# Attention tail of the fused layer rescheduled: earlier transposes and projection, token rows summed early, channel-major Z, projection bias placed in PSUM by ScalarE

A Trainium2 kernel in raw Bass, reviewed for correctness before it was run.

## The reference

~~~python
import numpy as np
import jax
import jax.numpy as jnp
def _softmax(x, axis=-1):
    return jax.nn.softmax(x, axis=axis)
def _gelu(x):
    return jax.nn.gelu(x, approximate=True)
def _silu(x):
    return jax.nn.silu(x)
def _sigmoid(x):
    return jax.nn.sigmoid(x)
def _layernorm(x, axis=-1, eps=1e-05):
    m = jnp.mean(x, axis=axis, keepdims=True)
    v = jnp.var(x, axis=axis, keepdims=True)
    return (x - m) / jnp.sqrt(v + eps)
def _scatter_add(tgt, idx, src, axis=0):
    return tgt.at[idx].add(src)
def _segment_sum(src, seg, n):
    return jax.ops.segment_sum(src, seg, n)
kernel_name = 'mk_prb_d1_jaxref_r8_3d8673'
def setup_inputs(seed: int=0):
    np.random.seed(seed)
    _w = jnp.asarray
    def _L0_attn_setup():
        import jax, jax.numpy as jnp
        import numpy as np
        from jax import lax
        SPLIT = 8
        DIM = 16
        EPS = 1e-05
        def _branch(q, k, v, cw, cb, H_sp, W_sp, Hg, Wg):
            B, N, C = q.shape
            hd = C
            scale = hd ** (-0.5)
            wsz = H_sp * W_sp
            nh, nw = (Hg // H_sp, Wg // W_sp)
            def part(t):
                t = t.reshape(B, nh, H_sp, nw, W_sp, C).transpose(0, 1, 3, 2, 4, 5)
                return t.reshape(-1, wsz, 1, hd).transpose(0, 2, 1, 3)
            vimg = v.reshape(B, nh, H_sp, nw, W_sp, C).transpose(0, 1, 3, 5, 2, 4)
            vimg = vimg.reshape(-1, C, H_sp, W_sp)
            lepe = lax.conv_general_dilated(vimg, cw, (1, 1), [(1, 1), (1, 1)], dimension_numbers=('NCHW', 'OIHW', 'NCHW'), feature_group_count=C)
            lepe = lepe + cb[None, :, None, None]
            lepe = lepe.reshape(-1, 1, hd, wsz).transpose(0, 1, 3, 2)
            vw = vimg.reshape(-1, 1, hd, wsz).transpose(0, 1, 3, 2)
            attn = jax.nn.softmax(part(q) * scale @ jnp.swapaxes(part(k), -1, -2), axis=-1)
            out = attn @ vw + lepe
            out = out.transpose(0, 2, 1, 3).reshape(B, nh, nw, H_sp, W_sp, C)
            out = out.transpose(0, 1, 3, 2, 4, 5).reshape(B, N, C)
            return out
        key = jax.random.key(seed)
        ks = jax.random.split(key, 8)
        B, H, W = (8, 256, 256)
        d = DIM
        h = d // 2
        return {'x': jax.random.normal(ks[0], (B, H, W), jnp.float32), 'qkv_w': jax.random.normal(ks[1], (d, 3 * d), jnp.float32) * d ** (-0.5), 'conv_w0': jax.random.normal(ks[2], (h, 1, 3, 3), jnp.float32) * 0.3, 'conv_b0': jax.random.normal(ks[3], (h,), jnp.float32) * 0.02, 'conv_w1': jax.random.normal(ks[4], (h, 1, 3, 3), jnp.float32) * 0.3, 'conv_b1': jax.random.normal(ks[5], (h,), jnp.float32) * 0.02, 'proj_w': jax.random.normal(ks[6], (d, d), jnp.float32) * d ** (-0.5), 'proj_b': jax.random.normal(ks[7], (d,), jnp.float32) * 0.02, 'ln_w': jnp.ones((d,), jnp.float32), 'ln_b': jnp.zeros((d,), jnp.float32)}
    _L0_attn_in = _L0_attn_setup()
    def _L0_ffn_setup():
        import jax, jax.numpy as jnp
        import numpy as np
        H = 256
        I = 176
        E = 16
        G = 4
        TOPK_GROUP = 2
        TOP_K = 6
        N_SHARED = 2
        SCALE_FACTOR = 2.5
        B, S = (2, 256)
        def _gate(hs_flat, gate_weight, bias):
            T = hs_flat.shape[0]
            logits = hs_flat @ gate_weight.T
            scores = jax.nn.sigmoid(logits)
            scores_for_choice = scores + bias[None, :]
            gs = scores_for_choice.reshape(T, G, E // G)
            group_scores = jnp.sum(jax.lax.top_k(gs, 2)[0], axis=-1)
            _, group_idx = jax.lax.top_k(group_scores, TOPK_GROUP)
            group_mask = jnp.zeros((T, G), scores.dtype).at[jnp.arange(T)[:, None], group_idx].set(1.0)
            score_mask = jnp.repeat(group_mask, E // G, axis=1)
            tmp_scores = jnp.where(score_mask > 0, scores_for_choice, 0.0)
            _, topk_idx = jax.lax.top_k(tmp_scores, TOP_K)
            topk_weight = jnp.take_along_axis(scores, topk_idx, axis=1)
            topk_weight = topk_weight / (jnp.sum(topk_weight, axis=-1, keepdims=True) + 1e-20)
            topk_weight = topk_weight * SCALE_FACTOR
            return (topk_idx, topk_weight)
        key = jax.random.key(seed)
        ks = jax.random.split(key, 8)
        scale = 0.01
        SI = I * N_SHARED
        return {'hidden_states': jax.random.normal(ks[0], (B, S, H), jnp.float32), 'gate_weight': jax.random.uniform(ks[1], (E, H), jnp.float32, -0.05, 0.05), 'e_score_correction_bias': jnp.zeros((E,), jnp.float32), 'gate_proj': jax.random.normal(ks[2], (E, I, H), jnp.float32) * scale, 'up_proj': jax.random.normal(ks[3], (E, I, H), jnp.float32) * scale, 'down_proj': jax.random.normal(ks[4], (E, H, I), jnp.float32) * scale, 'shared_gate_w': jax.random.normal(ks[5], (SI, H), jnp.float32) * scale, 'shared_up_w': jax.random.normal(ks[6], (SI, H), jnp.float32) * scale, 'shared_down_w': jax.random.normal(ks[7], (H, SI), jnp.float32) * scale}
    _L0_ffn_in = _L0_ffn_setup()
    _d = {'L0_attn_x': _L0_attn_in['x'], 'L0_attn_qkv_w': _L0_attn_in['qkv_w'], 'L0_attn_conv_w0': _L0_attn_in['conv_w0'], 'L0_attn_conv_b0': _L0_attn_in['conv_b0'], 'L0_attn_conv_w1': _L0_attn_in['conv_w1'], 'L0_attn_conv_b1': _L0_attn_in['conv_b1'], 'L0_attn_proj_w': _L0_attn_in['proj_w'], 'L0_attn_proj_b': _L0_attn_in['proj_b'], 'L0_attn_ln_w': _L0_attn_in['ln_w'], 'L0_attn_ln_b': _L0_attn_in['ln_b'], 'L0_ffn_gate_weight': _L0_ffn_in['gate_weight'], 'L0_ffn_e_score_correction_bias': _L0_ffn_in['e_score_correction_bias'], 'L0_ffn_gate_proj': _L0_ffn_in['gate_proj'], 'L0_ffn_up_proj': _L0_ffn_in['up_proj'], 'L0_ffn_down_proj': _L0_ffn_in['down_proj'], 'L0_ffn_shared_gate_w': _L0_ffn_in['shared_gate_w'], 'L0_ffn_shared_up_w': _L0_ffn_in['shared_up_w'], 'L0_ffn_shared_down_w': _L0_ffn_in['shared_down_w']}
    _x0 = _d['L0_attn_x']
    _d['L0_attn_x'] = jax.random.normal(jax.random.fold_in(jax.random.key(seed), 1), (2, 1024, 256), dtype=_x0.dtype)
    del _x0
    return _d
def reference(L0_attn_x, L0_attn_qkv_w, L0_attn_conv_w0, L0_attn_conv_b0, L0_attn_conv_w1, L0_attn_conv_b1, L0_attn_proj_w, L0_attn_proj_b, L0_attn_ln_w, L0_attn_ln_b, L0_ffn_gate_weight, L0_ffn_e_score_correction_bias, L0_ffn_gate_proj, L0_ffn_up_proj, L0_ffn_down_proj, L0_ffn_shared_gate_w, L0_ffn_shared_up_w, L0_ffn_shared_down_w):
    def _L0_attn_ref(x, qkv_w, conv_w0, conv_b0, conv_w1, conv_b1, proj_w, proj_b, ln_w, ln_b):
        import jax, jax.numpy as jnp
        import numpy as np
        from jax import lax
        SPLIT = 8
        DIM = 16
        EPS = 1e-05
        def _branch(q, k, v, cw, cb, H_sp, W_sp, Hg, Wg):
            B, N, C = q.shape
            hd = C
            scale = hd ** (-0.5)
            wsz = H_sp * W_sp
            nh, nw = (Hg // H_sp, Wg // W_sp)
            def part(t):
                t = t.reshape(B, nh, H_sp, nw, W_sp, C).transpose(0, 1, 3, 2, 4, 5)
                return t.reshape(-1, wsz, 1, hd).transpose(0, 2, 1, 3)
            vimg = v.reshape(B, nh, H_sp, nw, W_sp, C).transpose(0, 1, 3, 5, 2, 4)
            vimg = vimg.reshape(-1, C, H_sp, W_sp)
            lepe = lax.conv_general_dilated(vimg, cw, (1, 1), [(1, 1), (1, 1)], dimension_numbers=('NCHW', 'OIHW', 'NCHW'), feature_group_count=C)
            lepe = lepe + cb[None, :, None, None]
            lepe = lepe.reshape(-1, 1, hd, wsz).transpose(0, 1, 3, 2)
            vw = vimg.reshape(-1, 1, hd, wsz).transpose(0, 1, 3, 2)
            attn = jax.nn.softmax(part(q) * scale @ jnp.swapaxes(part(k), -1, -2), axis=-1)
            out = attn @ vw + lepe
            out = out.transpose(0, 2, 1, 3).reshape(B, nh, nw, H_sp, W_sp, C)
            out = out.transpose(0, 1, 3, 2, 4, 5).reshape(B, N, C)
            return out
        B, H, W = x.shape
        Hg, Wg = (H // 4, W // 4)
        C = DIM
        tok = x.reshape(B, H * W // C, C)
        qkv = (tok @ qkv_w).reshape(B, -1, 3, C)
        q, k, v = (qkv[:, :, 0], qkv[:, :, 1], qkv[:, :, 2])
        h = C // 2
        x1 = _branch(q[..., :h], k[..., :h], v[..., :h], conv_w0, conv_b0, 1, SPLIT, Hg, Wg)
        x2 = _branch(q[..., h:], k[..., h:], v[..., h:], conv_w1, conv_b1, SPLIT, 1, Hg, Wg)
        att = jnp.concatenate([x1, x2], axis=-1) @ proj_w + proj_b
        mu = att.mean(-1, keepdims=True)
        var = ((att - mu) ** 2).mean(-1, keepdims=True)
        normed = (att - mu) * lax.rsqrt(var + EPS) * ln_w + ln_b
        tok = tok + normed
        return jnp.transpose(tok, (0, 2, 1)).reshape(B, H, W)
    def _L0_ffn_ref(hidden_states, gate_weight, e_score_correction_bias, gate_proj, up_proj, down_proj, shared_gate_w, shared_up_w, shared_down_w):
        import jax, jax.numpy as jnp
        import numpy as np
        H = 256
        I = 176
        E = 16
        G = 4
        TOPK_GROUP = 2
        TOP_K = 6
        N_SHARED = 2
        SCALE_FACTOR = 2.5
        B, S = (2, 256)
        def _gate(hs_flat, gate_weight, bias):
            T = hs_flat.shape[0]
            logits = hs_flat @ gate_weight.T
            scores = jax.nn.sigmoid(logits)
            scores_for_choice = scores + bias[None, :]
            gs = scores_for_choice.reshape(T, G, E // G)
            group_scores = jnp.sum(jax.lax.top_k(gs, 2)[0], axis=-1)
            _, group_idx = jax.lax.top_k(group_scores, TOPK_GROUP)
            group_mask = jnp.zeros((T, G), scores.dtype).at[jnp.arange(T)[:, None], group_idx].set(1.0)
            score_mask = jnp.repeat(group_mask, E // G, axis=1)
            tmp_scores = jnp.where(score_mask > 0, scores_for_choice, 0.0)
            _, topk_idx = jax.lax.top_k(tmp_scores, TOP_K)
            topk_weight = jnp.take_along_axis(scores, topk_idx, axis=1)
            topk_weight = topk_weight / (jnp.sum(topk_weight, axis=-1, keepdims=True) + 1e-20)
            topk_weight = topk_weight * SCALE_FACTOR
            return (topk_idx, topk_weight)
        b, s, h = hidden_states.shape
        hs = hidden_states.reshape(-1, h)
        T = hs.shape[0]
        topk_idx, topk_weight = _gate(hs, gate_weight, e_score_correction_bias)
        comb = jnp.zeros((T, E), hs.dtype).at[jnp.arange(T)[:, None], topk_idx].add(topk_weight)
        out = jnp.zeros_like(hs)
        for e in range(E):
            g = hs @ gate_proj[e].T
            u = hs @ up_proj[e].T
            inter = jax.nn.silu(g) * u
            out = out + comb[:, e:e + 1] * (inter @ down_proj[e].T)
        y = out.reshape(b, s, h)
        sg = hidden_states @ shared_gate_w.T
        su = hidden_states @ shared_up_w.T
        shared_out = jax.nn.silu(sg) * su @ shared_down_w.T
        return y + shared_out
    x = L0_attn_x
    xn = _layernorm(x, axis=-1)
    x = x + _L0_attn_ref(xn, L0_attn_qkv_w, L0_attn_conv_w0, L0_attn_conv_b0, L0_attn_conv_w1, L0_attn_conv_b1, L0_attn_proj_w, L0_attn_proj_b, L0_attn_ln_w, L0_attn_ln_b) + _L0_ffn_ref(xn, L0_ffn_gate_weight, L0_ffn_e_score_correction_bias, L0_ffn_gate_proj, L0_ffn_up_proj, L0_ffn_down_proj, L0_ffn_shared_gate_w, L0_ffn_shared_up_w, L0_ffn_shared_down_w)
    return x
_drawn_inputs = setup_inputs
def setup_inputs(seed=0):
    import zlib
    import numpy as np
    out = dict(_drawn_inputs(seed))
    spreads = {'L0_attn_ln_w': (1.0, 0.2),
     'L0_attn_ln_b': (0.0, 0.1),
     'L0_ffn_e_score_correction_bias': (0.0, 0.8)}
    factors = {'L0_attn_conv_b1': 3.861,
     'L0_attn_proj_b': 2.912,
     'L0_ffn_gate_weight': 8.0,
     'L0_ffn_gate_proj': 8.0,
     'L0_ffn_up_proj': 8.0,
     'L0_ffn_down_proj': 8.0,
     'L0_ffn_shared_gate_w': 8.0,
     'L0_ffn_shared_up_w': 8.0,
     'L0_ffn_shared_down_w': 8.0,
     'L0_attn_conv_b0': 3.847}
    for name, (base, spread) in spreads.items():
        noise = np.random.default_rng([zlib.crc32(name.encode()), seed]).standard_normal(out[name].shape)
        drawn = base * np.exp(spread * noise) if base else spread * noise
        out[name] = jnp.asarray(drawn.astype(out[name].dtype))
    for name, factor in factors.items():
        out[name] = (out[name] * factor).astype(out[name].dtype)
    return out
~~~

## The kernel before

This version passed the check below.

Parts that the change does not touch are left out, as marked.

~~~python
from contextlib import ExitStack
import concourse.bass as bass
from concourse import mybir
F32 = mybir.dt.float32
F32R = mybir.dt.float32r
I32 = mybir.dt.int32
ALU = mybir.AluOpType
ACT = mybir.ActivationFunctionType
AX = mybir.AxisListType
P = 128
B = 2
ROWS = 1024
H = 256
KT = H // P
T = B * ROWS
C = 16
TOK = H // C
WIN = 8
HD = C // 2
NE = 16
TOP = 6
I = 176
HALF = I // 2
SI = 2 * I
NBLK = 4
BT = T // NBLK
TILES = BT // P
SHARED = -(-SI // P)
UNITS = SHARED * NBLK
UP = 2 * KT * P
WTILE = UP + H
LN_EPS = 1e-5
COMBO = 3 * HD * P
NT = T * TOP // P + NE - 1
RT = NT + 1
KEEP = 8
WHOLE_TILES = 4096 - P
REC = KT * 2 * I + 2 * H
XW = H + NE
RING = 7
LEAD = 4
LANES = 6
FLIGHT_AHEAD, FLIGHT = 2, 3
PAIRS = 22
PACED = 40
YRING = 4
WINDOW_OPS = (41, 39, 39, 39)
AHEAD = 11
SENT_BY = 32
MARKS = (4, 6, 9, 12, 14, 15, 16)
FLOORS = 3
PARTS = len(MARKS) + 1
READY = {0: MARKS[0] * TOP}
for _n, _mark in enumerate(MARKS[:FLOORS]):
    READY[_mark * TOP - NE + 1] = (MARKS[_n + 1] if _n + 1 < FLOORS else TOK) * TOP
ENDS = MARKS[FLOORS - 1:]
DONE = {first: min(mark * TOP + NE - 1, NT) for first, mark in zip((0,) + ENDS, ENDS)}
C_QKV, C_PROJ, C_GATE = 0, 3 * C, 4 * C
C_ROW = C_GATE + KT * NE
R_BIAS, R_LNW, R_LNB, R_PB, R_CW, R_CB = 0, NE, NE + C, NE + 2 * C, NE + 3 * C, NE + 3 * C + 6 * HD
CONSTS = C_ROW + R_CB + 1
WARM_UP, KEEP_WARM = 22, 10
VISITS = C // 2
SHARED_NORMS = range(4, VISITS)
LTS = 4
ROWS_AT = 6
QKV_JOBS = B * WIN * 2
EARLY_JOBS = QKV_JOBS // 2
FIRST_JOBS = 6
JOBS_BEHIND = (0, 2, 3, 4, 5)
LO_POOL = 1
SILS = 3
ROUTE_PLAN = {-1: 23, 0: 1, 1: 1, 2: 8, 3: 4, 4: 2}
ROUTE_BEHIND = {4: 12}
HEADS_PLAN = {7: 1, 8: 2, 9: 2, 10: 1, 11: 1}
TAIL = NE - 2
XCHUNKS = ((0, 4), (4, 10), (10, 16))
OUT_CHUNKS = ((0, 4), (4, 8), (8, 12), (12, 15), (15, 16))
ATTX_AT = {40: ((0, 0),), 41: ((0, 1),), 42: ((0, 2),), 43: ((0, 3),), 44: ((1, 0),), 45: ((1, 1),), 46: ((1, 2),), 47: ((1, 3),),
           65: ((2, 0),), 66: ((2, 1),), 67: ((2, 2),), 68: ((2, 3),), 84: ((3, 0), (3, 1)), 85: ((3, 2), (3, 3))}
TRANSPOSES_AT = {50: (0,), 51: (1,), 52: (2,), 53: (3,), 54: (4,), 55: (5,), 56: (6,), 57: (7,),
                 87: (8, 9), 88: (10, 11), 89: (12, 13), 90: (14, 15)}
LEPE_FROM = {1: 18, 2: 30, 3: 58}
LEPE_AT = {first + n // 2: tuple((b, m // HD, m % HD) for m in (n, n + 1)) for b, first in LEPE_FROM.items() for n in range(0, 2 * HD, 2)}
LEPE_HOME = {1: 0, 2: 0, 3: 1}
XN_AT = 87
XN_OUT_AT = 32
FULL = T * TOP // P
PADS_AT = 2
PROJECTIONS_AT = {91 + j: (j,) for j in range(8)}
PROJECTION_WEIGHTS_AT = range(85, 89)
NORM_AT = 100
GROUPS = ((0, 3), (3, 6), (6, 9), (9, 12), (12, 14), (14, 15), (15, 16))
WIDE = 3
FETCHES = tuple((first, last, k) for first, last in GROUPS for k in range(TOP))
FEW, PLACES = 4, 7
EARLY = FEW
GENS = 6
ADD_AT = {}
for _n, _t in enumerate((74, 74, 75, 75, 79, 80, 82, 84, 86, 87, 89, 91, 92, 93, 94, 95, 97, 98, 99, 100, 101, 102, 104, 105)):
    ADD_AT.setdefault(_t, []).append(_n)
def place_of(n):
    return n % FEW if n < 2 * FEW else n % PLACES
def before_at(n):
    return next((m for m in range(n - 1, -1, -1) if place_of(m) == place_of(n)), None)
def fetched(n):
    return sum(last - first for first, last, _ in (FETCHES[m] for m in range(n + 1) if place_of(m) == place_of(n)))
def quota_until(t):
    return min(sum(WINDOW_OPS) - AHEAD, 7 * min(t, SENT_BY) // 4 + (18 * max(t - SENT_BY, 0) + 9) // 10)
def attention_quota(t):
    return quota_until(t + 1) - quota_until(t)
def late_jobs(s):
    if s not in JOBS_BEHIND:
        return (), (), ()
    n = FIRST_JOBS + 2 * JOBS_BEHIND.index(s)
# ... lines 116 to 118 left out
def job(n):
    if n < EARLY_JOBS:
        return 0, n // 2, n % 2
    return 1, n % WIN, (n - EARLY_JOBS) // WIN
class Tally:
    def __init__(self):
        self.n = 0
    def add(self, k=1):
        self.n += k
    def value(self):
        return self.n
def build(nc, x, wall, wexp, consts, out):
    ctx = ExitStack()
    with ctx:
# ... lines 133 to 141 left out
        def sem(name):
            return ctx.enter_context(nc.semaphore(name))
        xn_dram = nc.dram_tensor("xn_dram", [T, H], F32).ap()
        xs_dram = nc.dram_tensor("xs_dram", [(NT + 1) * P, XW], F32).ap()
# ... lines 146 to 224 left out
        guA = [ctx.enter_context(nc.psum_tensor(f"gate{i}", [P, BT], F32)) for i in range(2)]
        guB = [ctx.enter_context(nc.psum_tensor(f"up{i}", [P, BT], F32)) for i in range(2)]
        ps_y = ctx.enter_context(nc.psum_tensor("ps_y", [P, TILES * H], F32))
        misc = [ctx.enter_context(nc.psum_tensor(f"misc{i}", [P, 512], F32)) for i in range(2)]
# ... lines 229 to 233 left out
        sent = [sem(f"sent{i}") for i in range(LANES)]
        xg_in = [sem(f"xg_in{i}") for i in range(RING)]
        put = [sem(f"put{i}") for i in range(YRING)]
        got = [sem(f"got{i}") for i in range(PLACES)]
        added = sem("added")
        masks, zeros, gen, stat = sem("masks"), sem("zeros"), sem("gen"), sem("stat")
        rstd_ok, shift_ok, xn_ok, xn_odd = sem("rstd_ok"), sem("shift_ok"), sem("xn_ok"), sem("xn_odd")
        proj_ok, gw_ok, blk_ok, tp, hi_ok, lo_ok = sem("proj_ok"), sem("gw_ok"), sem("blk_ok"), sem("tp"), sem("hi_ok"), sem("lo_ok")
        lt_ps, lt_sb, both_ok, logit_ps, sig_ok = sem("lt_ps"), sem("lt_sb"), sem("both_ok"), sem("logit_ps"), sem("sig_ok")
        qkv_ps, qkv_ok, qkv_odd = sem("qkv_ps"), sem("qkv_ok"), sem("qkv_odd")
        tables, tri_ok, sel_ok, prefix_ps, ediag_ok, erow_ps, rows_ok = (
            sem("tables"), sem("tri_ok"), sem("sel_ok"), sem("prefix_ps"), sem("ediag_ok"), sem("erow_ps"), sem("rows_ok"))
        slots_ok, weights_ok, norm_ok = sem("slots_ok"), sem("weights_ok"), sem("norm_ok")
        places_ok = sem("places_ok")
        early_ok = sem("early_ok")
        wsplit_hi, wsplit_lo = sem("wsplit_hi"), sem("wsplit_lo")
        g_ps, u_ps, sil_ok, m_ok, ihi_ok, ilo_ok, ilo_dve = (
            sem("g_ps"), sem("u_ps"), sem("sil_ok"), sem("m_ok"), sem("ihi_ok"), sem("ilo_ok"), sem("ilo_dve"))
        d_ok, y_ok = sem("d_ok"), sem("y_ok")
        first_ps, second_ps, xt_sb, gate_ok, mid_ok, it_sb, y_sb = (
            sem("first_ps"), sem("second_ps"), sem("xt_sb"), sem("gate_ok"), sem("mid_ok"), sem("it_sb"), sem("y_sb"))
        step, sub_ok, exp_ok, att_ok, attx_ok = sem("step"), sem("sub_ok"), sem("exp_ok"), sem("att_ok"), sem("attx_ok")
        at_ps, at_sb, z_ps, z_sb, sq_ok = sem("at_ps"), sem("at_sb"), sem("z_ps"), sem("z_sb"), sem("sq_ok")
        var_ok, dev_ok = sem("var_ok"), sem("dev_ok")
        lepe_ok, lepe_used = sem("lepe_ok"), sem("lepe_used")
        row = cst[:, C_ROW:CONSTS]
        begins = sc[:, 0:5 * (PARTS + 1) * NE].rearrange("p (n e) -> p n e", n=5)
        seg = sc[:, HD * P - TOK * NE:]
        xw = xrow[:, :].rearrange("p (c w) -> p c w", w=XW)
        attT = qkv[:, 0:4096].rearrange("p (m h r) -> p m h r", h=2, m=16)
        Z = qkv[:, 4096:8192]
        xn2 = qkv[:, 8192:12288]
        SC, VAL, PAIR, GS, GR, BEAT, EIGHT, SUM, ONE, TWO = 0, 256, 512, 896, 960, 1024, 1280, 1408, 1536, 1792
        MORE, SAME, COUNT = 512, 768, 1024
        prodf = prod[:, :, :].rearrange("p a b -> p (a b)")
        def area(a, n):
            return prodf[:, a:a + n]
        def ce(a):
            return area(a, 256).rearrange("p (c e) -> p c e", e=NE)
        def lane_runs():
            return [(slice(32 * a + b, 32 * a + 32, 2), b, slice(a, 64, 4)) for a in range(4) for b in range(B)]
        def by_lane(table, b, r):
            return table[ROWS * b:ROWS * (b + 1), :].rearrange("(c r) w -> r c w", c=C)[r]
        places = [gat[:, i, :] for i in range(FEW - 1)] + [spare[:, :], sc[:, 0:WIDE * H]] + [prod[:, i, H:H + WIDE * H] for i in range(2)]
        def lepe(b, side):
            o = LEPE_HOME[b] * COMBO + (side + 1) * HD * P
            return qkv[:, o:o + HD * P]
        def bank(n):
            return (misc[1][:, :], ps_y[:, 0:2 * H], ps_y[:, 2 * H:4 * H])[n % 3]
        def normed(engine, n):
            both = sum(m in SHARED_NORMS for m in range(n + 1))
# ... lines 285 to 307 left out
        def zero_tiles(engine, t0, t1, done):
            engine.dma_start(xs_dram[t0 * P:t1 * P, :].rearrange("(t p) w -> p t w", p=P),
                             zrow[:, :].unsqueeze(1).to_broadcast([P, t1 - t0, XW])).then_inc(done, 16)
        def zero_pads(engine, queue, quads):
            engine.wait_ge(pads_ok, 1)
# ... lines 313 to 328 left out
        def store_out(engine, i, b, done):
            c0, c1 = OUT_CHUNKS[i]
            engine.wait_ge(norm_ok, (c1 - 1) // TILES + 1)
            engine.wait_ge(added, TOP * sum(first < c1 for first, _ in GROUPS))
            for run, b_of, r in lane_runs():
                if b_of == b:
                    engine.dma_start(out[b].rearrange("(c r) w -> r c w", c=C)[r, c0:c1, :],
                                     yacc[run, c0 * H:c1 * H].rearrange("p (c w) -> p c w", w=H)).then_inc(done, 16)
        block = ctx.enter_context(nc.Block())
        @block.sync
        def _(sp):
            for n in range(len(XCHUNKS)):
                load_x(sp, n, 0)
                if n == 1:
                    sp.dma_start(cst[:, :], consts).then_inc(cst_in, 16)
            for m in range(SHARED):
                sp.dma_start(raw[:, m, :], wall[m]).then_inc(raw_in[m], 16)
            sp.wait_ge(zeros, 1)
            zero_tiles(sp, FULL, NT + 1, tail_zeros)
            for e in range(TAIL):
                sp.dma_start(wrec[:, e * REC:(e + 1) * REC], wexp[:, e * REC:(e + 1) * REC]).then_inc(w_in, 16)
            zero_pads(sp, nc.sync, range(0, NE // 2, 4))
            sp.wait_ge(d_ok, UNITS)
            sp.wait_ge(erow_ps, 1)
            sp.wait_ge(rows_ok, 2)
            sp.wait_ge(weights_ok, 1)
            sp.wait_ge(m_ok, UNITS)
            sp.dma_start(wrec[:, TAIL * REC:], wexp[:, TAIL * REC:]).then_inc(tail_in, 16)
            sp.wait_ge(qkv_ps, QKV_JOBS - WIN)
            def load_tile(t):
                if t in READY:
                    landed(sp, sent, READY[t])
                if t >= RING:
                    sp.wait_ge(mid_ok, t - RING + 1)
                sp.dma_start(xg[:, t % RING, :], xs_dram[t * P:(t + 1) * P, :]).then_inc(xg_in[t % RING], 16)
            def store_tile(t):
                sp.wait_ge(y_sb, t + 1)
                sp.dma_start(y_dram[t * P:(t + 1) * P, :], y_s[:, t % YRING, :]).then_inc(put[t % YRING], 16)
            for t in range(LEAD):
                load_tile(t)
            for t in range(NT + 3):
                if t + LEAD < NT:
                    load_tile(t + LEAD)
                if t >= 3:
                    store_tile(t - 3)
                if t - XN_OUT_AT in range(2 * 4):
                    run, b, r = lane_runs()[t - XN_OUT_AT]
                    sp.dma_start(by_lane(xn_dram, b, r), xw[run, :, 0:H]).then_inc(xn_out, 16)
                if XN_AT <= t < XN_AT + 2 * 4:
                    sp.wait_ge(attx_ok, 16)
                    sp.wait_ge(xn_out, 16 * 8)
                    run, b, r = lane_runs()[t - XN_AT]
                    sp.dma_start(xn2[run, :], xn_dram[ROWS * b:ROWS * (b + 1), :].rearrange("(k m) w -> k (m w)", m=TOK)[r]
                                 ).then_inc(xn_in, 16)
            for i in range(len(OUT_CHUNKS)):
                store_out(sp, i, 0, out_sp)
            sp.wait_ge(out_sp, 16 * 4 * len(OUT_CHUNKS))
            for i in range(YRING):
                sp.wait_ge(put[i], 16 * len(range(i, NT, YRING)))
        @block.gpsimd
        def _(pool):
            nc.gpsimd.memset(ident[:, :], 0.0).then_inc(gen, 1)
            nc.gpsimd.memset(mask8[:, :], 1.0).then_inc(gen, 1)
            nc.gpsimd.memset(expo[:, :], -0.5).then_inc(gen, 1)
            nc.gpsimd.memset(zrow[:, :], 0.0).then_inc(zeros, 1)
# ... lines 394 to 420 left out
            nc.gpsimd.iota(lane_f[:, :], [[0, 1]], base=0, channel_multiplier=P,
                           allow_small_or_imprecise_dtypes=True).then_inc(tables, 1)
            pool.wait_ge(gen, GENS)
            nc.gpsimd.affine_select(out=prod[:, 1, P:2 * P], in_=prod[:, 1, 0:P], compare_op=ALU.is_ge, fill=0.0, base=-1,
# ... lines 425 to 453 left out
            for n, (first, last, k) in enumerate(FETCHES):
# ... lines 455 to 462 left out
                if before_at(n) is not None:
                    pool.wait_ge(added, before_at(n) + 1)
                elif n >= FEW:
                    pool.wait_ge(att_ok, 2 * B)
# ... lines 467 to 472 left out
        def _(act):
            def split_hi(m):
                act.wait_ge(raw_in[m], 16)
                nc.scalar.activation(w_hi[:, m, :], raw[:, m, :], ACT.Copy).then_inc(wsplit_hi, 1)
            def norm(n):
                act.wait_ge(shift_ok, [q for q in range(len(XCHUNKS)) if XCHUNKS[q][0] <= 2 * n][-1] + 1)
# ... lines 479 to 481 left out
            def high(n):
                act.wait_ge(tp, n + 1)
                nc.scalar.activation(xT_hi[:, :, 2 * n * P:(2 * n + 2) * P].rearrange("p k (c l) -> p c k l", c=2),
                                     bank(n).rearrange("p (c k l) -> p c k l", c=2, k=KT), ACT.Copy).then_inc(hi_ok, 1)
            def logits_out(n):
                act.wait_ge(lt_ps, n + 1)
                if n >= LTS:
                    act.wait_ge(logit_ps, n - LTS + 1)
                nc.scalar.activation(lt[:, n % LTS, :], lt_bank(n), ACT.Copy).then_inc(lt_sb, 1)
            def qkv_store(n):
                bt, i, jh = job(n)
# ... lines 493 to 505 left out
            def hi(u):
                if u >= 2:
                    act.wait_ge(d_ok, u - 1)
                act.wait_ge(m_ok, u + 1)
                nc.scalar.activation(in_hi[:, u % 2, :], sil[:, u % SILS, :], ACT.Copy).then_inc(ihi_ok, 1)
            load_x(act, 0, 1)
            act.wait_ge(zeros, 1)
# ... lines 513 to 529 left out
            act.wait_ge(logit_ps, VISITS)
            nc.scalar.activation(area(SC, 256), misc[0][:, 0:TOK * NE], ACT.Sigmoid).then_inc(sig_ok, 1)
            for u in range(UNITS):
                first, second, last = late_jobs(u - 2)
# ... lines 534 to 549 left out
            def columns(t):
                if t - 3 in EXP_AT:
                    act.wait_ge(xt_sb, t)
                act.wait_ge(second_ps, rounds(t, -2))
                nc.scalar.activation(xgT[:, t % 2, :], guB[t % 2][:, 0:H], ACT.Copy).then_inc(xt_sb, 1)
            def gate(t):
                act.wait_ge(first_ps, t + 1)
# ... lines 557 to 559 left out
            def middle(t):
                if t in EXP_AT:
                    act.wait_ge(it_sb, t)
                act.wait_ge(first_ps, t + 3)
                nc.scalar.activation(interT[:, t % 2, :], ps_y[0:HALF, t % 2 * 2 * H + H:(t % 2 + 1) * 2 * H], ACT.Copy).then_inc(it_sb, 1)
            def result(t):
                if t + 2 in EXP_AT and t:
# ... lines 567 to 570 left out
                elif t == 0:
                    act.wait_ge(qkv_ps, QKV_JOBS)
                nc.scalar.activation(y_s[:, t % YRING, :], ps_y[:, t % 2 * 2 * H:t % 2 * 2 * H + H], ACT.Copy).then_inc(y_sb, 1)
            def lepe_products(t):
                for b, side, d in LEPE_AT.get(t, ()):
                    if (side, d) == (0, 0):
# ... lines 577 to 579 left out
                        else:
                            act.wait_ge(lepe_used, b - 1)
                            act.wait_ge(qkv_odd, EARLY_JOBS // 4)
                    tap = R_CW + (b % 2 * 3 + 2 * side) * HD + d
# ... lines 584 to 588 left out
            def late_step(t):
                lepe_products(t)
                for b, piece in ATTX_AT.get(t, ()):
# ... lines 592 to 595 left out
                    act.wait_ge(att_ok, b + 1)
                    src = qkv[:, b * COMBO:b * COMBO + HD * P]
                    dst = xrow[:, bt * 2048:(bt + 1) * 2048].rearrange("p (i j r d) -> p r d i j", i=WIN, j=16, r=2)[:, br]
                    if br == 0:
                        src = src.rearrange("p (d i j) -> p d i j", d=HD, i=WIN)
                    else:
                        src = src.rearrange("p (d j i) -> p d i j", d=HD, i=WIN)
                    some = slice(2 * piece, 2 * piece + 2)
                    nc.scalar.activation(dst[:, some], src[:, some], ACT.Copy).then_inc(attx_ok, 1)
                for j in TRANSPOSES_AT.get(t, ()):
                    bt, i = divmod(j, WIN)
                    act.wait_ge(at_ps, j + 1)
                    for l in range(2):
                        src = misc[j % 2][:, 0:2 * P].rearrange("p (h c a l) -> p l h c a", h=2, a=4, l=2)[:, l]
                        dst = qkv[:, 0:4096].rearrange("p (v a h l e c b) -> p v e b l h c a", v=4, a=4, h=2, l=2, e=2, b=B
                                                       )[:, i % 4, i // 4, bt, l]
                        last_copy = nc.scalar.activation(dst, src, ACT.Identity, bias=row[:, R_CB:R_CB + 1])
                    last_copy.then_inc(at_sb, 1)
                if t == NORM_AT:
                    act.wait_ge(var_ok, 1)
                    nc.scalar.activation(prod[:, 0, 0:2 * P], mx[:, :, :].rearrange("p h t -> p (h t)"), ACT.Sqrt).then_inc(dev_ok, 1)
                for j in PROJECTIONS_AT.get(t, ()):
                    act.wait_ge(z_ps, j + 1)
                    nc.scalar.activation(xrow[:, j * 512:(j + 1) * 512], misc[j % 2][:, :], ACT.Square).then_inc(sq_ok, 1)
            act.wait_ge(qkv_ps, QKV_JOBS - WIN)
            act.wait_ge(d_ok, UNITS)
            columns(0)
            columns(1)
            for t in range(NT + 3):
                if t < NT:
                    gate(t)
                if 2 <= t < NT + 2 and t - 1 not in EXP_AT:
                    middle(t - 2)
                if t in EXP_AT:
                    exponentials(EXP_AT[t])
                else:
                    if t >= 3:
                        result(t - 3)
                    if t + 2 < NT:
                        columns(t + 2)
# ... lines 636 to 638 left out
            act.wait_ge(out_act, 16 * 4 * len(OUT_CHUNKS))
        @block.tensor
        def _(pe):
            pe.wait_ge(masks, 1)
            for _ in range(WARM_UP):
                nc.tensor.matmul(guA[0][:, 0:P], ident[:, :], ident[:, :], start=True, stop=True)
            def transposes(n):
                if n >= 3:
# ... lines 647 to 672 left out
            def qkv_job(n):
# ... lines 674 to 685 left out
                if n == EARLY_JOBS + 2:
                    pe.wait_ge(y_ok, NBLK)
                if before >= 0:
                    if on_vector(before):
# ... lines 690 to 707 left out
            def expert_rows():
                pe.wait_ge(ediag_ok, 1)
                nc.tensor.matmul(misc[0][:, 384:512], all1[:, :], ediag[:, :], start=True, stop=True,
                                 skip_group_check=True).then_inc(erow_ps, 1)
            def gate_up(u, between):
                tile, b = u % SHARED, u // SHARED
                if u >= 2:
                    pe.wait_ge(m_ok, u - 1)
                else:
                    pe.wait_ge(lt_sb, VISITS)
                pe.wait_ge(lo_ok, VISITS if b else 2)
                pe.wait_ge(wsplit_lo, tile + 1)
                for a, (ps, done) in enumerate(((guA[u % 2], g_ps), (guB[u % 2], u_ps))):
# ... lines 721 to 788 left out
            def middle(t):
# ... lines 790 to 795 left out
                for k in range(2):
                    o = t % 2 * 2 * H + H + k * P
                    last = nc.tensor.transpose(ps_y[0:HALF, o:o + P], inter_s[:, t % 2, k * HALF:(k + 1) * HALF], ident[:, :])
                return last
            def down_tile(t, record):
                pe.wait_ge(it_sb, t + 1)
                for k in range(2):
                    last = nc.tensor.matmul(ps_y[:, t % 2 * 2 * H:t % 2 * 2 * H + H], interT[:, t % 2, k * P:(k + 1) * P],
                                            wrec[0:HALF, bass.ds(record + KT * 2 * I + k * H, H)], start=(k == 0), stop=(k == 1))
                return last
            def transpose_attention(j):
                bt, i = divmod(j, WIN)
                pe.wait_ge(attx_ok, 8 * bt + 8)
                if j >= 2:
                    pe.wait_ge(at_sb, j - 1)
                for h in range(2):
                    a0 = bt * 2048 + i * 256 + h * P
                    last = nc.tensor.transpose(misc[j % 2][:, h * P:(h + 1) * P], xrow[:, a0:a0 + P], ident[:, :])
                last.then_inc(at_ps, 1)
            def project(j):
                if j == 0:
                    pe.wait_ge(proj_ok, 1)
                    pe.wait_ge(at_sb, 16)
                if j >= 2:
                    pe.wait_ge(z_sb, j - 1)
                nc.tensor.matmul(misc[j % 2][:, :], ones[:, :], prow[:, :].unsqueeze(1).to_broadcast([2, 4, P]),
                                 start=True, stop=False, skip_group_check=True)
                for c in range(4):
                    last = nc.tensor.matmul(misc[j % 2][:, c * P:(c + 1) * P], attT[:, 2 * j + c // 2, c % 2], pblk[:, :],
                                            start=False, stop=True, skip_group_check=True)
                last.then_inc(z_ps, 1)
            pe.wait_ge(rows_ok, 2)
            sets = [[pe.alloc_register(f"w_of{s}_{i}") for i in range(4)] for s in range(2)]
            held = {}
            pe.wait_ge(m_ok, UNITS)
            for n in range(EARLY_JOBS, QKV_JOBS):
                qkv_job(n)
            columns(0).then_inc(second_ps, 1)
            columns(1).then_inc(second_ps, 1)
            pe.wait_ge(w_in, 16 * TAIL)
            pe.wait_ge(tail_in, 16)
            for t in range(NT + 3):
                if t < NT:
                    if t % 4 == 0:
                        group = sets[t // 4 % 2]
                        nc.tensor.load(group, w_row[0:1, t:t + 4])
                        for i in range(4):
                            held[t + i] = nc.tensor.snap(group[i], min_val=0, max_val=(NE - 1) * REC)
                    last = gate_up_tile(t, held[t])
                if 2 <= t <= NT + 1:
# ... lines 846 to 858 left out
        def _(dve):
# ... lines 860 to 863 left out
            def settle(but=0):
                dve.wait_ge(step, mine.value() - but)
            def tt(o, a, b, op, but=0):
                settle(but)
                do(nc.vector.tensor_tensor(o, a, b, op))
# ... lines 869 to 910 left out
            def projection_weights():
# ... lines 912 to 933 left out
                nc.vector.tensor_tensor(prow[:, :].rearrange("p (j c) -> p j c", c=C), hi_row.unsqueeze(1).to_broadcast([2, WIN, C]),
                                        lo_row.unsqueeze(1).to_broadcast([2, WIN, C]), ALU.add).then_inc(proj_ok, 1)
            def dispatch_constants():
                dve.wait_ge(tables, 3)
# ... lines 938 to 1129 left out
            def tile_experts():
                dve.wait_ge(weights_ok, 1)
                dve.wait_ge(erow_ps, 1)
                nc.vector.tensor_scalar(w_row[:, :], misc[0][0:1, 384:384 + RT], float(REC), None, ALU.mult).then_inc(rows_ok, 1)
                nc.vector.tensor_scalar(e_row[:, :], misc[0][0:1, 384:384 + RT], float(H), None, ALU.add).then_inc(rows_ok, 1)
            def mult(u):
                dve.wait_ge(u_ps, u + 1)
# ... lines 1137 to 1174 left out
            def attention():
                kwq = "p (k w q) -> p k w q"
                for b in range(2 * B):
# ... lines 1178 to 1208 left out
                    settle()
                    nc.vector.tensor_tensor(sk, sk, tm.unsqueeze(1).to_broadcast([P, WIN, P]), ALU.subtract).then_inc(sub_ok, 1)
                    yield
                    br = b % 2
# ... lines 1213 to 1217 left out
                    for side, (o, i) in enumerate(((slice(1, 8), slice(0, 7)), (slice(0, 7), slice(1, 8)))):
# ... lines 1219 to 1222 left out
                        else:
# ... lines 1224 to 1227 left out
                            if side:
                                sum_up.then_inc(lepe_used, 1)
                            else:
                                do(sum_up)
                        yield
                    if b:
                        dve.wait_ge(lepe_used, b)
                    dve.wait_ge(exp_ok, b + 1)
                    settle()
# ... lines 1237 to 1242 left out
                    yield
                    def value(n, but):
                        pk = sk[:, n].rearrange("p (w q) -> p w q", q=WIN)
                        vk = vv.rearrange("p (d w k) -> p k d w", d=HD, k=WIN)[:, n]
# ... lines 1247 to 1249 left out
                    for n in range(0, WIN, 2):
# ... lines 1251 to 1257 left out
                        if n + 2 < WIN:
                            do(nc.vector.tensor_tensor(q, q, prod[:, 1, :], ALU.add))
                        else:
                            nc.vector.tensor_tensor(q, q, prod[:, 1, :], ALU.add).then_inc(att_ok, 1)
                        yield
# ... lines 1263 to 1268 left out
                dve.wait_ge(xt_sb, t)
                dve.wait_ge(second_ps, rounds(t, -2))
                nc.vector.tensor_copy(xgT[:, t % 2, :], guB[t % 2][:, 0:H]).then_inc(xt_sb, 1)
            def tile_middle(t):
                if t:
                    dve.wait_ge(it_sb, t)
                dve.wait_ge(first_ps, t + 3)
                nc.vector.tensor_copy(interT[:, t % 2, :], ps_y[0:HALF, t % 2 * 2 * H + H:(t % 2 + 1) * 2 * H]).then_inc(it_sb, 1)
            def tile_result(t):
                if t:
                    dve.wait_ge(y_sb, t)
                dve.wait_ge(second_ps, rounds(t, 3))
                if t >= YRING:
                    dve.wait_ge(put[t % YRING], 16 * (t // YRING))
                nc.vector.tensor_copy(y_s[:, t % YRING, :], ps_y[:, t % 2 * 2 * H:t % 2 * 2 * H + H]).then_inc(y_sb, 1)
            Zt = Z.rearrange("p (t c) -> p t c", c=C)
            var = mx[:, :, :].rearrange("p h t -> p (h t)")
            dev, newton = prod[:, 0, 0:2 * P], prod[:, 1, 0:2 * P]
            def projected(j):
                dve.wait_ge(sq_ok, j + 1)
                nc.vector.tensor_tensor(Zt[:, 32 * j:32 * j + 32, :], misc[j % 2][:, :].rearrange("p (t c) -> p t c", c=C),
                                        row[:, R_LNW:R_LNW + C].unsqueeze(1).to_broadcast([P, 32, C]), ALU.mult).then_inc(z_sb, 1)
                do(nc.vector.tensor_reduce(var[:, 32 * j:32 * j + 32],
                                           xrow[:, j * 512:(j + 1) * 512].rearrange("p (t c) -> p t c", c=C), AX.X, ALU.add))
            def normalise():
                settle()
                nc.vector.tensor_scalar(var, var, 1.0 / C, LN_EPS, ALU.mult, ALU.add).then_inc(var_ok, 1)
                yield
                dve.wait_ge(dev_ok, 1)
                do(nc.vector.reciprocal(dev, dev))
                yield
                tt(newton, dev, dev, ALU.mult)
                tt(newton, newton, var, ALU.mult)
                yield
                settle()
                do(nc.vector.tensor_scalar(newton, newton, -0.5, 1.5, ALU.mult, ALU.add))
                tt(dev, dev, newton, ALU.mult)
                yield
                dve.wait_ge(z_sb, 8)
                dve.wait_ge(xn_in, 16 * 8)
                xt = xn2.rearrange("p (t c) -> p t c", c=C)
                for b in range(NBLK):
                    some = slice(TILES * b, TILES * b + TILES)
                    part = Zt[:, :, some]
                    acc = yacc[:, b * 1024:(b + 1) * 1024].rearrange("p (c t) -> p c t", c=TILES)
                    tt(part, part, dev.unsqueeze(2).to_broadcast([P, 2 * P, TILES]), ALU.mult)
                    yield
                    tt(part, part, xt[:, :, some], ALU.add)
                    yield
                    settle()
                    dve.wait_ge(added, sums.value())
                    nc.vector.tensor_tensor(acc, acc, part.rearrange("p t c -> p c t"), ALU.add).then_inc(norm_ok, 1)
                    parts.add()
                    yield
            sums, parts = Tally(), Tally()
            def add_results(n):
                first, last, _ = FETCHES[n]
                acc = yacc[:, first * H:last * H]
                dve.wait_ge(got[place_of(n)], 16 * fetched(n))
                if sums.value():
                    dve.wait_ge(added, sums.value())
                if parts.value():
                    dve.wait_ge(norm_ok, parts.value())
                nc.vector.tensor_tensor(acc, acc, places[place_of(n)][:, 0:(last - first) * H], ALU.add).then_inc(added, 1)
                sums.add()
            route = routing()
            heads = attention()
            for u in range(-1, UNITS):
                if u >= 0:
                    mult(u)
                if u > LO_POOL:
                    lo(u - 1)
                for _ in range(ROUTE_PLAN.get(u, 0)):
                    next(route, None)
                if u == UNITS - 1:
                    lo(u)
                if u >= SHARED + 1 and (u - 1) % SHARED == 0:
                    y_sum(u // SHARED - 1)
                for _ in range(ROUTE_BEHIND.get(u, 0)):
                    next(route, None)
                if u == ROWS_AT + 2:
                    assert next(route, None) is None
                    tile_experts()
                for _ in range(HEADS_PLAN.get(u, 0)):
                    next(heads)
            y_sum(NBLK - 1)
            zeros_left(dve)
            for i in range(EARLY_JOBS // 4):
# ... lines 1357 to 1359 left out
            dve.wait_ge(qkv_ps, QKV_JOBS)
            late = normalise()
            weights = projection_weights()
            sets = [[dve.alloc_register(f"weight_of{s}_{i}") for i in range(4)] for s in range(2)]
            dve.wait_ge(rows_ok, 2)
            for t in range(NT):
# ... lines 1366 to 1369 left out
                if t - 1 in EXP_AT and t >= 2:
                    tile_middle(t - 2)
                middle(t, held[t % 4])
                if t in EXP_AT:
                    if t >= 3:
                        tile_result(t - 3)
                    tile_columns(t + 2)
                for _ in range(attention_quota(t)):
                    next(heads)
                if t in PROJECTION_WEIGHTS_AT:
                    next(weights, None)
                for j in PROJECTIONS_AT.get(t - 1, ()):
                    projected(j)
                for n in ADD_AT.get(t, ()):
                    add_results(n)
                if t >= NORM_AT:
                    next(late)
            assert next(heads, None) is None
            for i, _ in enumerate(late):
                if i % 2:
                    add_results(sums.value())
            for n in range(sums.value(), len(FETCHES)):
                add_results(n)
EXP_AT = {next(t for t in range(1, NT) if quota_until(t - 1) >= sum(WINDOW_OPS[:b]) + 17 - AHEAD): b for b in range(2 * B)}
def kernel(**inputs):
    import numpy as np
    import concourse.bacc as bacc
    from concourse.bass_utils import run_bass_kernel_spmd as run
    a = {k: np.asarray(v) for k, v in inputs.items()}
    def tiles_up(w):
        w = np.concatenate([w, np.zeros((-len(w) % P, H), w.dtype)])
        return w.reshape(-1, P, KT, P).transpose(0, 3, 2, 1)
# ... lines 1402 to 1416 left out
    bias = np.tile(np.concatenate([a["L0_attn_conv_b0"], a["L0_attn_conv_b1"]]), WIN)[:, None]
    gate = a["L0_ffn_gate_weight"].T.reshape(KT, P, NE).transpose(1, 0, 2).reshape(P, KT * NE)
    consts = np.ascontiguousarray(np.concatenate(
        [np.tile(a["L0_attn_qkv_w"], (WIN, 1)), np.tile(a["L0_attn_proj_w"], (WIN, 1)), gate,
# ... lines 1421 to 1423 left out
    args = [nc.dram_tensor(k, v.shape, mybir.dt.from_np(v.dtype), kind="ExternalInput").ap() for k, v in arrays.items()]
    o = nc.dram_tensor("out", (B, ROWS, H), F32, kind="ExternalOutput").ap()
# ... lines 1426 to 1429 left out
~~~

## The change

The change shortens the end of the kernel, where the attention projection and its layer norm run beside the last expert tiles. The normalised token rows are loaded at step 76 into the part of `qkv` that frees first, and are added to `yacc` by four separate vector operations, so the norm phase drops from three operations per block to two. Z is stored channel-major, so the scaling and final add run along contiguous columns. From the third projection on, ScalarE writes the projection bias into the PSUM bank, and PE adds its four matmuls on top instead of issuing a bias matmul.

~~~diff
--- before.py
+++ after.py
@@ -76,29 +76,31 @@
 TAIL = NE - 2
 XCHUNKS = ((0, 4), (4, 10), (10, 16))
 OUT_CHUNKS = ((0, 4), (4, 8), (8, 12), (12, 15), (15, 16))
 ATTX_AT = {40: ((0, 0),), 41: ((0, 1),), 42: ((0, 2),), 43: ((0, 3),), 44: ((1, 0),), 45: ((1, 1),), 46: ((1, 2),), 47: ((1, 3),),
-           65: ((2, 0),), 66: ((2, 1),), 67: ((2, 2),), 68: ((2, 3),), 84: ((3, 0), (3, 1)), 85: ((3, 2), (3, 3))}
+           65: ((2, 0),), 66: ((2, 1),), 67: ((2, 2),), 68: ((2, 3),), 83: ((3, 0), (3, 1)), 84: ((3, 2), (3, 3))}
 TRANSPOSES_AT = {50: (0,), 51: (1,), 52: (2,), 53: (3,), 54: (4,), 55: (5,), 56: (6,), 57: (7,),
-                 87: (8, 9), 88: (10, 11), 89: (12, 13), 90: (14, 15)}
+                 85: (8, 9), 86: (10, 11), 87: (12, 13), 88: (14, 15)}
 LEPE_FROM = {1: 18, 2: 30, 3: 58}
 LEPE_AT = {first + n // 2: tuple((b, m // HD, m % HD) for m in (n, n + 1)) for b, first in LEPE_FROM.items() for n in range(0, 2 * HD, 2)}
 LEPE_HOME = {1: 0, 2: 0, 3: 1}
-XN_AT = 87
+XN_AT = 76
+XT_AT = {84: 0, 86: 1, 88: 2, 90: 3}
 XN_OUT_AT = 32
 FULL = T * TOP // P
 PADS_AT = 2
-PROJECTIONS_AT = {91 + j: (j,) for j in range(8)}
-PROJECTION_WEIGHTS_AT = range(85, 89)
-NORM_AT = 100
+PROJECTIONS_AT = {89 + j: (j,) for j in range(8)}
+PROJECTION_WEIGHTS_AT = range(83, 87)
+NORM_AT = 98
 GROUPS = ((0, 3), (3, 6), (6, 9), (9, 12), (12, 14), (14, 15), (15, 16))
 WIDE = 3
 FETCHES = tuple((first, last, k) for first, last in GROUPS for k in range(TOP))
 FEW, PLACES = 4, 7
 EARLY = FEW
 GENS = 6
 ADD_AT = {}
-for _n, _t in enumerate((74, 74, 75, 75, 79, 80, 82, 84, 86, 87, 89, 91, 92, 93, 94, 95, 97, 98, 99, 100, 101, 102, 104, 105)):
+for _n, _t in enumerate((74, 75, 76, 77, 79, 80, 82, 83, 85, 86, 87, 88, 89, 91, 92, 93, 94, 95, 96, 97, 98, 99, 101, 102,
+                          105, 106, 107, 108, 109, 110)):
     ADD_AT.setdefault(_t, []).append(_n)
 def place_of(n):
     return n % FEW if n < 2 * FEW else n % PLACES
 def before_at(n):
@@ -255,15 +257,16 @@
         step, sub_ok, exp_ok, att_ok, attx_ok = sem("step"), sem("sub_ok"), sem("exp_ok"), sem("att_ok"), sem("attx_ok")
         at_ps, at_sb, z_ps, z_sb, sq_ok = sem("at_ps"), sem("at_sb"), sem("z_ps"), sem("z_sb"), sem("sq_ok")
         var_ok, dev_ok = sem("var_ok"), sem("dev_ok")
         lepe_ok, lepe_used = sem("lepe_ok"), sem("lepe_used")
+        bias_ok, xt_ok = sem("bias_ok"), sem("xt_ok")
         row = cst[:, C_ROW:CONSTS]
         begins = sc[:, 0:5 * (PARTS + 1) * NE].rearrange("p (n e) -> p n e", n=5)
         seg = sc[:, HD * P - TOK * NE:]
         xw = xrow[:, :].rearrange("p (c w) -> p c w", w=XW)
         attT = qkv[:, 0:4096].rearrange("p (m h r) -> p m h r", h=2, m=16)
-        Z = qkv[:, 4096:8192]
-        xn2 = qkv[:, 8192:12288]
+        xn2 = qkv[:, 4096:8192]
+        Z = qkv[:, 8192:12288]
         SC, VAL, PAIR, GS, GR, BEAT, EIGHT, SUM, ONE, TWO = 0, 256, 512, 896, 960, 1024, 1280, 1408, 1536, 1792
         MORE, SAME, COUNT = 512, 768, 1024
         prodf = prod[:, :, :].rearrange("p a b -> p (a b)")
         def area(a, n):
@@ -374,9 +377,10 @@
                 if t - XN_OUT_AT in range(2 * 4):
                     run, b, r = lane_runs()[t - XN_OUT_AT]
                     sp.dma_start(by_lane(xn_dram, b, r), xw[run, :, 0:H]).then_inc(xn_out, 16)
                 if XN_AT <= t < XN_AT + 2 * 4:
-                    sp.wait_ge(attx_ok, 16)
+                    sp.wait_ge(attx_ok, 12)
+                    sp.wait_ge(lepe_used, 3)
                     sp.wait_ge(xn_out, 16 * 8)
                     run, b, r = lane_runs()[t - XN_AT]
                     sp.dma_start(xn2[run, :], xn_dram[ROWS * b:ROWS * (b + 1), :].rearrange("(k m) w -> k (m w)", m=TOK)[r]
                                  ).then_inc(xn_in, 16)
@@ -616,8 +620,14 @@
                     nc.scalar.activation(prod[:, 0, 0:2 * P], mx[:, :, :].rearrange("p h t -> p (h t)"), ACT.Sqrt).then_inc(dev_ok, 1)
                 for j in PROJECTIONS_AT.get(t, ()):
                     act.wait_ge(z_ps, j + 1)
                     nc.scalar.activation(xrow[:, j * 512:(j + 1) * 512], misc[j % 2][:, :], ACT.Square).then_inc(sq_ok, 1)
+                for j in PROJECTIONS_AT.get(t + 1, ()):
+                    if j < 2:
+                        continue
+                    act.wait_ge(z_sb, j - 1)
+                    nc.scalar.activation(misc[j % 2][:, :].rearrange("p (t c) -> p t c", c=C),
+                                         row[:, R_PB:R_PB + C].unsqueeze(1).to_broadcast([P, 32, C]), ACT.Copy).then_inc(bias_ok, 1)
             act.wait_ge(qkv_ps, QKV_JOBS - WIN)
             act.wait_ge(d_ok, UNITS)
             columns(0)
             columns(1)
@@ -816,11 +826,12 @@
                 if j == 0:
                     pe.wait_ge(proj_ok, 1)
                     pe.wait_ge(at_sb, 16)
                 if j >= 2:
-                    pe.wait_ge(z_sb, j - 1)
-                nc.tensor.matmul(misc[j % 2][:, :], ones[:, :], prow[:, :].unsqueeze(1).to_broadcast([2, 4, P]),
-                                 start=True, stop=False, skip_group_check=True)
+                    pe.wait_ge(bias_ok, j - 1)
+                else:
+                    nc.tensor.matmul(misc[j % 2][:, :], ones[:, :], prow[:, :].unsqueeze(1).to_broadcast([2, 4, P]),
+                                     start=True, stop=False, skip_group_check=True)
                 for c in range(4):
                     last = nc.tensor.matmul(misc[j % 2][:, c * P:(c + 1) * P], attT[:, 2 * j + c // 2, c % 2], pblk[:, :],
                                             start=False, stop=True, skip_group_check=True)
                 last.then_inc(z_ps, 1)
@@ -1280,15 +1291,16 @@
                 dve.wait_ge(second_ps, rounds(t, 3))
                 if t >= YRING:
                     dve.wait_ge(put[t % YRING], 16 * (t // YRING))
                 nc.vector.tensor_copy(y_s[:, t % YRING, :], ps_y[:, t % 2 * 2 * H:t % 2 * 2 * H + H]).then_inc(y_sb, 1)
-            Zt = Z.rearrange("p (t c) -> p t c", c=C)
+            Zc = Z.rearrange("p (c t) -> p c t", c=C)
+            xt = xn2.rearrange("p (t c) -> p c t", c=C)
             var = mx[:, :, :].rearrange("p h t -> p (h t)")
             dev, newton = prod[:, 0, 0:2 * P], prod[:, 1, 0:2 * P]
             def projected(j):
                 dve.wait_ge(sq_ok, j + 1)
-                nc.vector.tensor_tensor(Zt[:, 32 * j:32 * j + 32, :], misc[j % 2][:, :].rearrange("p (t c) -> p t c", c=C),
-                                        row[:, R_LNW:R_LNW + C].unsqueeze(1).to_broadcast([P, 32, C]), ALU.mult).then_inc(z_sb, 1)
+                nc.vector.tensor_tensor(Zc[:, :, 32 * j:32 * j + 32], misc[j % 2][:, :].rearrange("p (t c) -> p c t", c=C),
+                                        row[:, R_LNW:R_LNW + C].unsqueeze(2).to_broadcast([P, C, 32]), ALU.mult).then_inc(z_sb, 1)
                 do(nc.vector.tensor_reduce(var[:, 32 * j:32 * j + 32],
                                            xrow[:, j * 512:(j + 1) * 512].rearrange("p (t c) -> p t c", c=C), AX.X, ALU.add))
             def normalise():
                 settle()
@@ -1304,30 +1316,34 @@
                 do(nc.vector.tensor_scalar(newton, newton, -0.5, 1.5, ALU.mult, ALU.add))
                 tt(dev, dev, newton, ALU.mult)
                 yield
                 dve.wait_ge(z_sb, 8)
+                for b in range(NBLK):
+                    part = Zc[:, TILES * b:TILES * b + TILES, :]
+                    acc = yacc[:, b * 1024:(b + 1) * 1024].rearrange("p (c t) -> p c t", c=TILES)
+                    tt(part, part, dev.unsqueeze(1).to_broadcast([P, TILES, 2 * P]), ALU.mult)
+                    yield
+                    settle()
+                    dve.wait_ge(xt_ok, NBLK)
+                    dve.wait_ge(added, sums.value())
+                    nc.vector.tensor_tensor(acc, acc, part, ALU.add).then_inc(norm_ok, 1)
+                    parts.add()
+                    yield
+            sums, parts, lines = Tally(), Tally(), Tally()
+            def add_rows(b):
+                acc = yacc[:, b * 1024:(b + 1) * 1024].rearrange("p (c t) -> p c t", c=TILES)
                 dve.wait_ge(xn_in, 16 * 8)
-                xt = xn2.rearrange("p (t c) -> p t c", c=C)
-                for b in range(NBLK):
-                    some = slice(TILES * b, TILES * b + TILES)
-                    part = Zt[:, :, some]
-                    acc = yacc[:, b * 1024:(b + 1) * 1024].rearrange("p (c t) -> p c t", c=TILES)
-                    tt(part, part, dev.unsqueeze(2).to_broadcast([P, 2 * P, TILES]), ALU.mult)
-                    yield
-                    tt(part, part, xt[:, :, some], ALU.add)
-                    yield
-                    settle()
-                    dve.wait_ge(added, sums.value())
-                    nc.vector.tensor_tensor(acc, acc, part.rearrange("p t c -> p c t"), ALU.add).then_inc(norm_ok, 1)
-                    parts.add()
-                    yield
-            sums, parts = Tally(), Tally()
+                dve.wait_ge(added, sums.value())
+                nc.vector.tensor_tensor(acc, acc, xt[:, TILES * b:TILES * b + TILES, :], ALU.add).then_inc(xt_ok, 1)
+                lines.add()
             def add_results(n):
                 first, last, _ = FETCHES[n]
                 acc = yacc[:, first * H:last * H]
                 dve.wait_ge(got[place_of(n)], 16 * fetched(n))
                 if sums.value():
                     dve.wait_ge(added, sums.value())
+                if lines.value():
+                    dve.wait_ge(xt_ok, lines.value())
                 if parts.value():
                     dve.wait_ge(norm_ok, parts.value())
                 nc.vector.tensor_tensor(acc, acc, places[place_of(n)][:, 0:(last - first) * H], ALU.add).then_inc(added, 1)
                 sums.add()
@@ -1381,10 +1397,12 @@
                 for j in PROJECTIONS_AT.get(t - 1, ()):
                     projected(j)
                 for n in ADD_AT.get(t, ()):
                     add_results(n)
+                if t in XT_AT:
+                    add_rows(XT_AT[t])
                 if t >= NORM_AT:
-                    next(late)
+                    next(late, None)
             assert next(heads, None) is None
             for i, _ in enumerate(late):
                 if i % 2:
                     add_results(sums.value())
~~~

## The check

The check is the build for the chip, then a run in the instruction-level simulator with its race detector on. The run must end, and the outputs must be finite and agree with the reference within bounds. The ways it can end:

A. it passes
B. a data race: two accesses to the same memory (SBUF, PSUM or DRAM) that nothing orders, a PSUM bank conflict among them
C. a semaphore race: a wait that different increments can meet, or an increment or clear that is not ordered with a wait and can change what the wait sees
D. deadlock or hang: instructions wait on each other for ever, whether the build finds the cycle, the simulator stops, or the run times out
E. NaN or inf turns up in an output or on the way
F. wrong values: finite, but they differ from the reference by more than the check allows
G. a read of memory that was never written or still holds another tile's data, or an access out of bounds
H. the build refuses the kernel: no space, an operand or instruction that the hardware rules do not allow, or a check of the builder such as low-precision accumulation
I. the chip stops the program with an error

## The review, before the run

**PSUM seed, the riskiest idea.** For `j >= 2` no matmul has `start=True`, so the sum depends on the written-bits.
- Projections 0 and 1 still run the `ones` matmul with `start=True` over all 512 columns and 128 partitions of `misc[0]` and `misc[1]`, which leaves every bit set.
- Nothing later in either bank issues `start=True`; the last transposes (14, 15) precede `project(0)` through `pe.wait_ge(at_sb, 16)`.
- The Trainium skill's PSUM page says ScalarE writes neither set nor clear these bits, and that a matmul without the first flag adds where the bit is set. The bias is therefore kept.
- `skip_group_check=True` is already on these matmuls.

**Order on `misc[j % 2]`.**
- The ACT seed for j waits `z_sb >= j - 1`, which is `projected(j-2)`. That operation itself waited for Square j-2, so both readers are done.
- PE waits `bias_ok >= j - 1`. Seeds start at j=2, so seed j is increment j-1.
- Square waits `z_ps`, and DVE waits `sq_ok`, so no two engines share the bank.

**Cycles.** Seed j sits in ACT step 88+j and needs DVE step 88+j, which needs `gate(88+j)`, issued earlier in the same ACT step. PE uses the seed at step 89+j. No cycle.

**Bias value, least trusted.** Square feeds the variance with no mean subtraction, so weights and bias must already be centred. `prow` comes from `projection_weights`, most of which is not shown. The seed reads `row[:, R_PB:R_PB + C]` on all 128 partitions. It is right if the centring is done in place on every partition. If only rows 0:2 or a scratch copy were centred, projections 2 to 7 would carry the mean of the bias. That is about 0.058/4 ≈ 0.015, against a projected spread estimated at somewhat under 1. The layout agrees: columns are (token, channel) on both sides.

**`xn2` at `qkv[4096:8192]`.** With `COMBO` = 3072 this covers three things:
- the second and third parts of branch 1, which are also `lepe(3, ·)`;
- the output of branch 2, at 6144–7168;
- one further part of branch 2.

`attx_ok >= 12` is the twelfth ACT copy, so branch 2's output has been read and `att_ok` is at least 3. `lepe_used >= 3` closes `lepe(3)`, whose second side carries the increment. DVE reaches that near step 72, before SP step 76.

**Z at `qkv[8192:12288]`.** This holds the rest of branch 2 and all of branch 3. First written after `sq_ok >= 1`, which follows `attx_ok` 16, all transposes and `project(0)`. No overlap with `attT` or `xn2`.

**Attention end.** `quota_until(83)` = 147 and `quota_until(82)` = 146, so attention ends at DVE step 82. The copies at ACT 83 and 84 and the transposes at PE 85 follow it. `projection_weights` still gets four calls, now at 83–86.

**`yacc`.** `add_rows` waits `xn_in >= 128` and all earlier `added`. Later `add_results` wait `xt_ok`, and the norm waits `xt_ok >= NBLK`. Stores wait `norm_ok` and `added`. All these sums commute.

**Generator and adds.** `normalise` now yields 12 times, at steps 98–109. Step 110 meets the end, covered by `next(late, None)`. `ADD_AT` covers n = 0..29, the last at 110 = NT-1. The tail adds 30..41. Fetch 24 needs 99 tiles, whose last store is SP step 101; its add is at 105. Places are reused only behind earlier `added` counts: fetch 29 needs 23.

**Shapes.** `Zc[:, :, 32j:32j+32]`, the transposed PSUM view and the LNW broadcast are all [P,16,32]. `part`, the `dev` broadcast and `acc` are [P,4,256]. `xt` slices four channels by 256 tokens. All of Z is written before it is read (`z_sb >= 8`).

Chances: A 80, B 5, C 1, D 3, E 1, F 7, G 1, H 2, I 0.
Forecast: A.

## The result

The version passed the check. It also gave the right result on a Trainium2 chip.

## Which parts matter

Each of these was run through the same check:

- the change without its part at lines 620 to 822 (from `act.wait_ge(qkv_ps, QKV_JOBS - WIN)`) of the kernel before: passed the check

## Why

The seeded bank is the boldest part. From `j = 2` on, PE issues only `start=False` matmuls, so the written-bits decide whether the bias survives. Projections 0 and 1 still run the `ones` matmul with `start=True` over all of `misc[0]` and `misc[1]`, which sets every bit. The transposes into these banks all come earlier, through `pe.wait_ge(at_sb, 16)` in `project(0)`. The Trainium skill's PSUM page says ScalarE writes leave the bits alone and that a matmul without the first flag adds where the bit is set. So the four matmuls add to the bias.

Hand-over on each bank is a closed chain:
- Seed j waits `act.wait_ge(z_sb, j - 1)`. That count comes from `projected(j-2)`, which waited for Square j-2. Both readers of the bank are done.
- PE waits `pe.wait_ge(bias_ok, j - 1)`. The first seed is j=2, so seed j is increment j-1.
- The seed also reads `row[:, R_PB:R_PB + C]` after `proj_ok`, though it never waits on it. `z_sb` needs `z_ps`, and `project(0)` waits `proj_ok`.

Two slips here could have hurt (not run). Seeding from j=0 would have left the bits to the earlier transposes, the last of which writes only columns 128 to 255 of a bank; bias elsewhere could be overwritten. Waiting `bias_ok >= j` at PE would have stalled: PE in `project(2)` would need two seeds, while seed 3 on ACT comes after Square 2, which waits for `project(2)`.

The run without lines 620 to 822, with a bias matmul in every projection, also passed. So the rest of the change stands without the seed, and the seed is not repairing anything else.

The early row load rests on two waits, one on `attx_ok` lowered from 16 to 12 and a new one on `lepe_used`. `xn2` at `qkv[4096:8192]` covers parts of branches 1 and 2 and both sides of `lepe(3, ·)`, which lie at 4096 to 6144. `sp.wait_ge(attx_ok, 12)` means branch 2's result has been copied out. `sp.wait_ge(lepe_used, 3)` means DVE has read `lepe(3)`. The second wait names the sum of those products directly; whether the tile loop's other waits, such as `mid_ok` in `load_tile`, would order the load behind that sum anyway was not run. SP has already issued the load of tile 80 when it stops at step 76, and DVE reaches the third `lepe_used` near step 72, so the wait closes no cycle.

Z now lies at 8192 to 12288, over the rest of branch 2 and all of branch 3. Its first write waits `sq_ok`, which follows all sixteen transposes and so `attx_ok` 16.

The sums into `yacc` are ordered in both directions. `add_rows` waits `added`; later `add_results` wait `xt_ok` up to `lines.value()`; the norm waits `xt_ok >= NBLK` and `added`; results after it wait `norm_ok`.

The schedule counts agree. `attention_quota(82)` is the last non-zero quota (146 to 147), so copies at 83 are late enough. `normalise` yields 12 times, and steps 98 to 110 make 13 calls. The old `next(late)` would have raised StopIteration while building; `next(late, None)` absorbs it.

Not settled: how `projection_weights` centres the bias, since most of it is left out. A pass within bounds fits centring on every partition, but the bound and the margin are not shown, so a small uncentred mean cannot be excluded. Nor is any speed gain shown.

## On a chip

The simulator follows the written-bits, but a pass there leaves open whether silicon adds to a bank that ScalarE has seeded; the Trainium skill's PSUM page reports measurements that agree with it. Here the version was also run on a Trainium2 chip and gave the right result, which supports this for these inputs.

## The review in hindsight

The forecast of A was right. The step that decided it was the PSUM argument: the `ones` matmuls of projections 0 and 1 set every bit in both banks, nothing shown later in them uses `start=True`, and the seed count in `bias_ok` starts at j=2. The address arithmetic for `xn2` was worked out with `COMBO` = 3072 and tied each overlap to one of the two waits. The generator count of 12 yields against 13 calls explained `next(late, None)`.

One link was left out. The seed reads `row[:, R_PB:R_PB + C]`, and the ACT code shown has no wait on `proj_ok`; the order holds through `z_sb`, `z_ps` and `project(0)`. The code shown is enough to place the seed after `proj_ok`.

The doubt about centring of the bias was fair, given the lines left out, and the share kept for F matches it. The runs do not show the centring directly.

## What to carry to other kernels

When an engine other than PE seeds a PSUM bank for accumulation, find the matmul that last set the written-bits of those columns on every 32-partition quadrant used, and check that no later first-flag matmul or transpose in that bank clears them. The seed must wait for the writer and every reader of the bank's previous contents, and PE must wait for that very seed. When a load moves earlier into shared memory, list every tenant of the new range and name the wait that retires each one.
